# A change to a kernel

A Trainium2 kernel in raw Bass. Each change is traced through the code before it is run; then its result is given, and at the end why.

## The inputs

The reference program's inputs, by name, type and shape:

~~~text
x: float32 [2, 512, 1024]
ctx_4096: float32 [2, 1024, 1024]
g_xattn: float32 [1]
g_ffn: float32 [1]
L0_xattn_x1_scale: float32 [1]
L0_xattn_x1_zp: float32 [1]
L0_xattn_x2_scale: float32 [1]
L0_xattn_x2_zp: float32 [1]
L0_ffn_router_w: float32 [1024, 16]
L0_ffn_router_b: float32 [16]
L0_ffn_router_bias: float32 [16]
L0_ffn_ew1: float32 [16, 1024, 256]
L0_ffn_eb1: float32 [16, 256]
L0_ffn_ew2: float32 [16, 1024, 256]
L0_ffn_eb2: float32 [16, 256]
L0_ffn_ew3: float32 [16, 256, 1024]
L0_ffn_eb3: float32 [16, 1024]
L0_ffn_sw1: float32 [1024, 512]
L0_ffn_sb1: float32 [512]
L0_ffn_sw2: float32 [1024, 512]
L0_ffn_sb2: float32 [512]
L0_ffn_sw3: float32 [512, 1024]
L0_ffn_sb3: float32 [1024]
~~~

## The kernel

This version passes the check below. Parts that the changes do not touch are left out, as marked.

~~~python
import concourse.bass as bass
from concourse import mybir
from contextlib import ExitStack
F32, F16, BF16, I32 = mybir.dt.float32, mybir.dt.float16, mybir.dt.bfloat16, mybir.dt.int32
ALU = mybir.AluOpType
ACT = mybir.ActivationFunctionType
AX = mybir.AxisListType.X
P = 128
B, S, D = 2, 512, 1024
KC = D // P
NT = B * S // P
TB = NT // B
E, INTER = 16, 256
GROUPS = 4
SI = 2 * INTER
SC = SI // P
HC = INTER // P
TOPK = 2
MAXT = E + (TOPK * NT * P - E) // P
# ... lines 20 to 26 left out
WS = 16.0
HS = 0.25
UPS = XS * WS
DNS = HS * WS
GS = 16.0
SELV = 4.0
EPS = 1e-5
BIG = 1e30
# ... lines 35 to 44 stand in the diff
            return es.enter_context(nc.sbuf_tensor(name, shape, dt))
        sems = {}
        def sem(name):
            sems[name] = es.enter_context(nc.semaphore(name))
            return sems[name]
        X = sb("X", [P, NT, D], F32)
        areaT = sb("areaT", [P, 8192], F32)
        area2 = sb("area2", [P, 4096], F32)
        ring = sb("ring", [P, 4, D], F32)
        rows = sb("rows", [P, 2, D], F32)
        areaQ = sb("areaQ", [P, 3072], F32)
        wrow = sb("wrow", [P, 2, 2 * D], F16)
        areaW = sb("areaW", [P, 8192], F32)
        SW3 = sb("SW3", [P, 2, SC, D], F16)
        areaH = sb("areaH", [P, 2048], F32)
        SA = sb("SA", [P, 2, S], F32)
# ... lines 61 to 65 left out
        XT = view(areaT, 0, 8192, F16, "p (h k t) -> p h k t", h=2, k=KC)
# ... lines 67 to 69 left out
        SW = view(areaW, 0, 8192, F16, "p (h k n) -> p h k n", h=2, k=KC)
# ... lines 71 to 74 left out
        W3S = [view(areaT, 4096 + 2048 * i, 2048, F16, "p (h c n) -> p h c n", h=2, c=HC) for i in range(2)]
        W3F = wrow[:, :, :].rearrange("p a n -> p (a n)").bitcast(F32).rearrange("p (c n) -> p c n", c=HC)
        W12S = [view(areaW, 4096 * i, 4096, F16, "p (h k n) -> p h k n", h=2, k=KC) for i in range(2)]
        XG = [view(area2, 1024 * i, 1024, F16, "p (h n) -> p h n", h=2) for i in range(2)]
        XGT = [view(area2, 2048 + 1024 * i, 1024, F16, "p (h k t) -> p h k t", h=2, k=KC) for i in range(2)]
        HF = [view(areaH, 256 * i, 256, F32) for i in range(2)]
        HSP = [view(areaH, 512 + 256 * i, 256, F16, "p (h n) -> p h n", h=2) for i in range(2)]
        HTS = [view(areaH, 1024 + 256 * i, 256, F16, "p (h c t) -> p h c t", h=2, c=HC) for i in range(2)]
        BS = sb("BS", [64, SI + D], F16)
        SEL = sb("SEL", [64, 3, P], F16)
        SELQ = sb("SELQ", [64, COLS], F32)
        RW32 = sb("RW32", [P, KC, E], F32)
        RW = sb("RW", [P, KC, 2, E], F16)
# ... lines 88 to 94 left out
        lnB = sb("lnB", [P, NT], F32)
        lnR = sb("lnR", [P, NT], F32)
        lnV = sb("lnV", [P, NT], F32)
        mhalf = sb("mhalf", [P, TB], F32)
# ... lines 99 to 104 stand in the diff
        iota = sb("iota", [P, P], F32)
        pcol = sb("pcol", [P, 8], F32)
        desc = sb("desc", [P, E], F32)
        TI = sb("TI", [P, COLS], I32)
        tok1 = sb("tok1", [P, 2], I32)
        RI = sb("RI", [P, MAXT + 1], I32)
        row1 = sb("row1", [P, 2], I32)
        GT = sb("GT", [P, MAXT + 1], F32)
# ... lines 113 to 116 left out
        CVS = sb("CVS", [P, 2, 2 * NT], F16)
        PS = es.enter_context(nc.psum_tensor("PS", [P, 8, 512], F32))
# ... lines 119 to 145 left out
        big = small(1024)
        GE = big[:, 0:2 * NT * 33].rearrange("p (j t a) -> p j t a", j=2, a=33)
        OB = view(areaQ, ofs[0] - 1024, 1024, F16, "p (j t s) -> p j t s", j=2, t=NT)
        OA = SA[:, :, :].rearrange("p a n -> p (a n)")[:, 0:768].bitcast(F16).rearrange("p (n w a) -> p n w a", w=3, a=32)
# ... lines 150 to 152 left out
        x_in = [sem(f"x_in{i}") for i in range(NT)]
        ring_in = [sem(f"ring_in{i}") for i in range(4)]
        sw1_in = [sem(f"sw1_in{i}") for i in range(4)]
        small_in, bias_in = sem("small_in"), sem("bias_in")
        consts, ident_rdy, v_chain = sem("consts"), sem("ident_rdy"), sem("v_chain")
        coef1, tanh_rdy, mv_rdy, rstd_rdy = sem("coef1"), sem("tanh_rdy"), sem("mv_rdy"), sem("rstd_rdy")
        var_eps = sem("var_eps")
        y_relu, y_rnd, q1_T = sem("y_relu"), sem("y_rnd"), sem("q1_T")
        q1_rdy = [sem("q1_rdy0"), sem("q1_rdy1")]
        r1_rdy, x_r1, x_ct, coef2 = sem("r1_rdy"), sem("x_r1"), sem("x_ct"), sem("coef2")
        sw_scaled, sw_lo2 = sem("sw_scaled"), sem("sw_lo2")
        c_relu, c_rnd, q2_rdy = sem("c_relu"), sem("c_rnd"), sem("q2_rdy")
        sw_hi, sw_lo = sem("sw_hi"), sem("sw_lo")
        r1_done, r1_read, col_done, col_read = sem("r1_done"), sem("r1_read"), sem("col_done"), sem("col_read")
        at_done, at_read = sem("at_done"), sem("at_read")
        ln_xs, ln_hi, ln_lo = sem("ln_xs"), sem("ln_hi"), sem("ln_lo")
        split_out = [sem("split_out0"), sem("split_out1")]
        tk_T, tk_hi, tk_lo = sem("tk_T"), sem("tk_hi"), sem("tk_lo")
        rw_hi, rw_lo, bs_zero, bs_hi, bs_lo = sem("rw_hi"), sem("rw_lo"), sem("bs_zero"), sem("bs_hi"), sem("bs_lo")
        su_done, su_silu, su_hf, su_hi, su_lo = sem("su_done"), sem("su_silu"), sem("su_hf"), sem("su_hi"), sem("su_lo")
        sd_done, sd_read, sd_copied, sd_sum = sem("sd_done"), sem("sd_read"), sem("sd_copied"), sem("sd_sum")
        lg_done, lg_read, lg_sub, lg_exp = sem("lg_done"), sem("lg_read"), sem("lg_sub"), sem("lg_exp")
        m_rdy, rank_done, rank_read = sem("m_rdy"), sem("rank_done"), sem("rank_read")
        lc_rdy, sum_in, gt_rdy = sem("lc_rdy"), sem("sum_in"), sem("gt_rdy")
        el_rdy, slot_rdy, ti_done, ti_rdy = sem("el_rdy"), sem("slot_rdy"), sem("ti_done"), sem("ti_rdy")
        gathers, tok_rdy, tok_in = sem("gathers"), sem("tok_rdy"), [sem("tok_in0"), sem("tok_in1")]
        w12_in, w3_in = [sem("w12_in0"), sem("w12_in1")], [sem("w3_in0"), sem("w3_in1")]
        w12_hi, w12_lo = [sem("w12_hi0"), sem("w12_hi1")], [sem("w12_lo0"), sem("w12_lo1")]
        w3_hi, w3_lo = [sem("w3_hi0"), sem("w3_hi1")], [sem("w3_lo0"), sem("w3_lo1")]
        sel_rdy = sem("sel_rdy")
        xg_T, xg_hi, xg_lo = sem("xg_T"), sem("xg_hi"), sem("xg_lo")
# ... lines 184 to 189 stand in the diff
                  + [("ctx", 1, k) for k in range(KC)] + [("sw3", 0, c) for c in range(SC)])
        RING_AT = {c: r for r, c in enumerate(CHUNKS)}
        def arrived(eng, r):
            eng.wait_ge(ring_in[r % 4], 16 * (r // 4 + 1))
        def consumed(r):
            kind, b, k = CHUNKS[r]
            if kind == "ctx":
                return q2_rdy, b * KC + k + 1
            if kind == "sw" and k >= KC // 2:
                return sw_lo2, k - KC // 2 + 1
            return sw_lo, (k if kind == "sw" else KC // 2 + k) + 1
        def tile_count(eng):
            return eng.value_load(ntiles[0:1, 0:1], min_val=MINT, max_val=MAXT)
        def loads_before(eng, t):
            return eng.value_load(LC[0:1, bass.ds(t, 1)], min_val=1, max_val=MAXT)
        @block.sync
        def _(sp):
            scalars = (x1_scale, x1_zp, x2_scale, x2_zp, g_xattn, g_ffn)
            for i in range(TB):
                sp.dma_start(X[:, i, :], x_t[i]).then_inc(x_in[i], 16)
                for n in range(2 * i, min(2 * i + 2, len(scalars))):
                    sp.dma_start(sc6[:, n:n + 1], scalars[n].partition_broadcast(P)).then_inc(small_in, 16)
            def load_chunk(r):
                kind, b, k = CHUNKS[r]
# ... lines 214 to 220 left out
                else:
                    sp.dma_start(ring[:, r % 4, :].rearrange("p (w n) -> p w n", w=2)[:, 0, :], sw1[rs, :])\
                        .then_inc(sw1_in[r % 4], 16)
                    sp.dma_start(ring[:, r % 4, SI:2 * SI], sw2[rs, :]).then_inc(ring_in[r % 4], 16)
# ... lines 225 to 227 left out
            for q in (0, 32):
                sp.dma_start(areaH[q:q + E, 0:INTER], eb1[:, :]).then_inc(bias_in, 16)
                sp.dma_start(areaH[q:q + E, INTER:SI], eb2[:, :]).then_inc(bias_in, 16)
                sp.dma_start(areaH[q:q + E, SI:SI + D], eb3[:, :]).then_inc(bias_in, 16)
                sp.dma_start(areaH[q + E:q + E + 1, SI:SI + D], sb3.rearrange("(a n) -> a n", a=1)).then_inc(bias_in, 16)
# ... lines 233 to 240 left out
            for i in range(TB, NT):
                sp.dma_start(X[:, i, :], x_t[i]).then_inc(x_in[i], 16)
# ... lines 243 to 257 left out
            def expert_of(t):
                return sp.value_load(EL[0:1, bass.ds(t, 1)], min_val=0, max_val=E - 1)
            def load_up(e, j):
                for w, lo in ((ew1, 0), (ew2, INTER)):
                    sp.dma_start(W12F[j][:, :, lo:lo + INTER],
                                 w[bass.ds(e, 1), :, :].rearrange("o (k p) n -> p (o k) n", p=P)).then_inc(w12_in[j], 16)
            def load_down(e, j):
# ... lines 265 to 275 stand in the diff
            load_up(expert_of(0), 0)
# ... lines 277 to 282 stand in the diff
                store_sum(i)
            sp.wait_ge(lc_rdy, 1)
            n = tile_count(sp)
            def step(a, j):
                first = isinstance(a, int) and a == 0
                loads = loads_before(sp, a)
                e_up, loads_up = expert_of(a + 2), loads_before(sp, a + 2)
                with sp.If(loads_up > loads):
                    sp.wait_ge(w12_lo[j], 4 * loads)
                    load_up(e_up, j)
                e_down = expert_of(a + 1)
                if first:
                    sp.wait_ge(w3_lo[0], 2)
                    load_down(e_down, 1)
                else:
                    loads_last, loads_down = loads_before(sp, a - 1), loads_before(sp, a + 1)
                    with sp.If(loads_down > loads_last):
                        sp.wait_ge(w3_lo[j], 2 * loads)
                        sp.sem_inc(w3_free, 1)
                        sp.wait_ge(w3_lo[1 - j], 2 * loads_last)
                        load_down(e_down, 1 - j)
            step(0, 0)
            step(1, 1)
            with sp.Fori(1, MINT // 2) as it:
# ... lines 307 to 321 stand in the diff
            nc.gpsimd.memset(SEL[:, 2, :], 0.0).then_inc(bs_zero, 1)
            nc.gpsimd.memset(idf[:, :], 0.0).then_inc(consts, 1)
            nc.gpsimd.memset(idh[:, :], 0.0).then_inc(consts, 1)
            nc.gpsimd.memset(tri[:, :], 1.0).then_inc(consts, 1)
            nc.gpsimd.memset(onesb[:, :], 1.0).then_inc(consts, 1)
            nc.gpsimd.memset(onesh[:, :], 1.0).then_inc(consts, 1)
            nc.gpsimd.iota(iota[:, :], pattern=[[1, P]], base=0, channel_multiplier=0,
                           allow_small_or_imprecise_dtypes=True).then_inc(consts, 1)
            nc.gpsimd.iota(pcol[:, :], pattern=[[P, 8]], base=0, channel_multiplier=1,
# ... lines 331 to 350 left out
            def lo_chunk(k):
                pool.wait_ge(sw_scaled, k - KC // 2 + 1)
                nc.gpsimd.tensor_tensor(SW[:, 1, k, :], ring[:, RING_AT["sw", 0, k] % 4, :], SW[:, 0, k, :],
                                        ALU.subtract).then_inc(sw_lo2, 1)
            for b in range(B):
# ... lines 356 to 364 left out
                for i in range(b * TB + 1, b * TB + TB):
                    pool.wait_ge(x_r1, i + 1)
                    nc.gpsimd.tensor_tensor(X[:, i, :], X[:, i, :], CT, ALU.add).then_inc(x_ct, 1)
# ... lines 368 to 376 left out
            def gather(t, j):
                pool.wait_ge(tok_rdy, t + 1)
                pool.sem_inc(gathers, 1)
                pool.indirect_dma_start(out=XG[j].rearrange("p h n -> p (h n)"), out_offset=None,
                                        in_=split_dram[:, :],
                                        in_offset=bass.IndirectOffsetOnAxis(tok1[:, j:j + 1], 0)).then_inc(tok_in[j], 16)
            pool.wait_ge(at_done, NT)
            pool.wait_ge(split_out[0], 16 * NT // 2)
            pool.wait_ge(split_out[1], 16 * NT // 2)
# ... lines 386 to 410 stand in the diff
            step(1, 1)
            with pool.Fori(1, MINT // 2) as it:
                step(2 * it, 0)
# ... lines 414 to 425 stand in the diff
            act.wait_ge(small_in, 96)
            nc.scalar.activation(cf[:, 0:2], sc6[:, 4:6], ACT.Tanh).then_inc(tanh_rdy, 1)
            def relu_x(i):
                act.wait_ge(coef1, i // TB + 1)
# ... lines 430 to 433 left out
                nc.scalar.activation(rows[:, i % 2, :], X[:, i, :], ACT.Relu, bias=lnB[:, i:i + 1],
                                     scale=lnA[:, i:i + 1]).then_inc(y_relu, 1)
            def evac_q1(i):
                act.wait_ge(q1_T, 2 * i + 1)
                nc.scalar.activation(Q1T[:, i % TB, 0:4, :].rearrange("p k t -> p (k t)"),
                                     PS[:, 2, :], ACT.Identity, bias=cf[:, 10:11]).then_inc(q1_rdy[0], 1)
            def relu_ctx(b, k):
                r = RING_AT["ctx", b, k]
                arrived(act, r)
                nc.scalar.activation(ring[:, r % 4, :], ring[:, r % 4, :], ACT.Relu, bias=sc6[:, 3:4],
                                     scale=cf[:, 2:3]).then_inc(c_relu, 1)
            def hi_chunk(kind, k):
# ... lines 446 to 450 left out
                nc.scalar.activation(dst, ring[:, r % 4, :], ACT.Copy, scale=WS).then_inc(sw_hi, 1)
                if kind == "sw" and k >= KC // 2:
                    nc.scalar.activation(ring[:, r % 4, :], ring[:, r % 4, :], ACT.Copy, scale=WS).then_inc(sw_scaled, 1)
# ... lines 454 to 458 left out
            def ln_hi_row(i):
# ... lines 460 to 464 left out
                nc.scalar.activation(rows[:, i % 2, :], X[:, i, :], ACT.Identity, bias=lnB[:, i:i + 1],
                                     scale=lnA[:, i:i + 1]).then_inc(ln_xs, 1)
# ... lines 467 to 469 left out
                nc.scalar.activation(wrow[:, i % 2, 0:D], rows[:, i % 2, :], ACT.Copy).then_inc(ln_hi, 1)
            def tk_lo_evac(i):
                act.wait_ge(tk_T, 2 * i + 2)
                nc.scalar.activation(XT[:, 1, :, i * P:(i + 1) * P], bank16(3), ACT.Copy).then_inc(tk_lo, 1)
            def su_act(u):
# ... lines 475 to 477 left out
                nc.scalar.activation(SA[:, u % 2, :], PS[:, 4 + 2 * (u % 2), :], ACT.Silu,
                                     bias=sbT[:, 0, u % SC:u % SC + 1], scale=1.0 / UPS).then_inc(su_silu, 1)
# ... lines 480 to 536 left out
            def split_up(loads, j):
                act.wait_ge(w12_in[j], 32 * loads)
                for q in range(4):
                    nc.scalar.activation(W12S[j][:, 0, 2 * q:2 * q + 2, :], W12F[j][:, 2 * q:2 * q + 2, :], ACT.Copy,
                                         scale=WS).then_inc(w12_hi[j], 1)
# ... lines 542 to 544 left out
            def tokens_low(t, j):
                act.wait_ge(xg_T, 2 * t + 2)
                nc.scalar.activation(XGT[j][:, 1, :, :], bank16(3), ACT.Copy).then_inc(xg_lo, 1)
            def tokens_of(t, j):
                nc.scalar.activation(tok1[:, j:j + 1], TI[:, bass.ds(t, 1)], ACT.Copy).then_inc(tok_rdy, 1)
            def copy_shared(i):
# ... lines 551 to 555 left out
                nc.scalar.activation(rows[:, i % 2, :].rearrange("p (h n) -> p h n", h=2), PS[:, pb:pb + 2, :],
                                     ACT.Copy, scale=cf[:, 11:12]).then_inc(sd_copied, 1)
            for i in range(TB - 1):
                copy_shared(i)
            for j in range(2):
                act.sem_inc(w12_hi[j], 4)
                act.sem_inc(w3_hi[j], 2)
# ... lines 563 to 567 left out
            act.wait_ge(el_rdy, 1)
            select(0, 0)
            tokens_low(0, 0)
            def split_down(loads, j):
# ... lines 572 to 577 stand in the diff
            def step(a, j):
                first = isinstance(a, int) and a == 0
                second = isinstance(a, int)
                if not first:
                    loads_next, loads_last = loads_before(act, a + 1), loads_before(act, a - 1)
                if not second:
                    loads, loads_two = loads_before(act, a), loads_before(act, a - 2)
                act.wait_ge(xg_T, 2 * a + 2)
                tokens_of(a + 2, j)
                tokens_low(a + 1, 1 - j)
                if first:
                    split_up(1, 1)
                else:
                    with act.If(loads_next > loads_last):
                        split_up(loads_next, 1 - j)
                act.wait_ge(up_done, a + 1)
                nc.scalar.activation(HF[j], PS[:, 4 + j, 0:INTER], ACT.Silu, scale=1.0 / UPS).then_inc(h_silu, 1)
                act.wait_ge(h_prod, a + 1)
                nc.scalar.activation(HSP[j][:, 0, :], HF[j], ACT.Copy, scale=HS / UPS).then_inc(h_hi, 1)
                if second:
                    split_down(1, j)
                else:
# ... lines 600 to 612 stand in the diff
            with act.Fori(1, MINT // 2) as it:
                step(2 * it, 0)
# ... lines 615 to 623 stand in the diff
            def link(ins):
                chain[0] += 1
                ins.then_inc(v_chain, 1)
                dve.wait_ge(v_chain, chain[0])
            v = nc.vector
            norms = [0]
            def bn(i):
                for h in range(2):
                    ins = v.bn_stats(stats[:, i, 6 * h:6 * h + 6], X[:, i, h * 512:(h + 1) * 512])
                link(ins)
                v.bn_aggr(mv[:, i, :], stats[:, i, :]).then_inc(mv_rdy, 1)
            def coefs(lo, n, scale_ap, scale, off_ap):
                sl = slice(lo, lo + n)
# ... lines 637 to 650 left out
            def round_x(i):
                dve.wait_ge(y_relu, i + 1)
                v.tensor_scalar(rows[:, i % 2, :], rows[:, i % 2, :], QMAX, ROUND, ALU.min, ALU.add).then_inc(y_rnd, 1)
# ... lines 654 to 661 left out
            def lo_chunk(kind, k):
                r = RING_AT[kind, 0, k]
                dve.wait_ge(sw_hi, (k if kind == "sw" else KC + k) + 1)
                W = SW if kind == "sw" else SW3
                v.scalar_tensor_tensor(W[:, 1, k, :], ring[:, r % 4, :], WS, W[:, 0, k, :], ALU.mult,
                                       ALU.subtract).then_inc(sw_lo, 1)
            def row_terms(b):
                dve.wait_ge(r1_done, b + 1)
                v.tensor_scalar(r1[:, :], PS[:, 2, 0:TB], cf[:, 7:8], None, ALU.mult).then_inc(r1_rdy, 1)
# ... lines 671 to 709 left out
            def su_dve(u):
# ... lines 711 to 714 left out
                v.scalar_tensor_tensor(HT[:, 1, u % SC, :], SA[:, u % 2, :], HS / UPS, HT[:, 0, u % SC, :], ALU.mult,
                                       ALU.subtract).then_inc(su_lo, 1)
            def sd_evac(i):
                dve.wait_ge(sd_done, i + 1)
                pb = SD_BANK[i]
                Xi = X[:, i, :].rearrange("p (h n) -> p h n", h=2)
                v.scalar_tensor_tensor(Xi, PS[:, pb:pb + 2, :], cf[:, 11:12], Xi, ALU.mult, ALU.add)\
                    .then_inc(sd_read, 1)
            def small_work():
                dve.wait_ge(bs_hi, 2)
                v.scalar_tensor_tensor(BS[32:64, 0:SI], areaH[32:64, 0:SI], UPS / SELV, BS[32:64, 0:SI], ALU.mult,
                                       ALU.subtract).then_inc(bs_lo, 1)
                v.scalar_tensor_tensor(BS[32:64, SI:], areaH[32:64, SI:SI + D], DNS / SELV, BS[32:64, SI:], ALU.mult,
                                       ALU.subtract).then_inc(bs_lo, 1)
# ... lines 729 to 734 stand in the diff
                link(v.tensor_tensor(lnR[0:64, 0:1], lnR[0:64, 0:1], lnR[0:64, 1:2], ALU.add))
                v.tensor_scalar(SEL[:, 2, :], onesh[0:64, :], lnR[0:64, 0:1], SELV, ALU.mult, ALU.mult)\
                    .then_inc(bs_lo, 1)
            def bc(ap, n):
# ... lines 739 to 741 left out
            def top1(onehot, val, tmp, n):
                link(v.tensor_reduce(m8, val, AX, ALU.max))
                link(v.tensor_tensor(tmp, val, bc(m8, n), ALU.is_equal))
                link(v.tensor_tensor(tmp, tmp, over_tiles(desc[:, E - n:E], n), ALU.mult))
                link(v.tensor_reduce(m8, tmp, AX, ALU.max))
                link(v.tensor_tensor(onehot, over_tiles(desc[:, E - n:E], n), bc(m8, n), ALU.is_equal))
            def route():
# ... lines 749 to 756 left out
                v.tensor_tensor(lg, lg, bc(m8, E), ALU.subtract).then_inc(lg_sub, 1)
# ... lines 758 to 785 left out
            def place():
# ... lines 787 to 825 left out
                link(v.tensor_scalar(ef[:, 40:73], iota[:, 0:33], float(P), None, ALU.mult))
# ... lines 827 to 829 left out
                                     ef[:, 40:73].unsqueeze(1).to_broadcast([P, 2 * NT, 33]), ALU.is_ge))
                af = aa.rearrange("p j t -> p (j t)")
                bf = bb.rearrange("p j t -> p (j t)")
                link(v.tensor_reduce(af, G, AX, ALU.add))
# ... lines 834 to 839 stand in the diff
                tk = pcol[:, 0:NT].unsqueeze(2).to_broadcast([P, NT, 32])
                for c in range(2):
                    o = OA[:, c * NT:(c + 1) * NT, 0, :]
                    link(v.scalar_tensor_tensor(o, tk, -float(T), o, ALU.add, ALU.mult))
                v.tensor_tensor(OB.rearrange("p j t s -> p (j t) s"), bf.unsqueeze(2).to_broadcast([P, 2 * NT, P]),
                                iota[:, :].unsqueeze(1).to_broadcast([P, 2 * NT, P]), ALU.is_equal).then_inc(slot_rdy, 1)
            def count_loads():
                pad = 32
                sums = [big[:, 0:pad + COLS], big[:, 128:128 + pad + COLS]]
                expert, load = big[:, 256:256 + COLS], big[:, 320:320 + COLS]
                nt = big[:, 384:385]
                link(v.memset(big[:, 0:256], 0.0))
# ... lines 852 to 863 left out
            v.reciprocal(cf[:, 3:4], sc6[:, 0:1]).then_inc(v_chain, 1)
# ... lines 865 to 920 left out
            tk_hi_evac(NT - 1)
            route()
            for c in range(SC):
                su_dve(SC + c)
# ... lines 925 to 930 stand in the diff
                    dve.wait_ge(w12_hi[j], 4 * loads + q + 1)
                    ks = slice(2 * q, 2 * q + 2)
                    v.scalar_tensor_tensor(W12S[j][:, 1, ks, :], W12F[j][:, ks, :], WS, W12S[j][:, 0, ks, :], ALU.mult,
                                           ALU.subtract).then_inc(w12_lo[j], 1)
            def tokens_high(t, j):
                dve.wait_ge(xg_T, 2 * t + 1)
                v.tensor_copy(XGT[j][:, 0, :, :], bank16(2)).then_inc(xg_hi, 1)
# ... lines 938 to 952 stand in the diff
                first = isinstance(a, int) and a == 0
                second = isinstance(a, int)
                if not first:
                    loads_next, loads_last = loads_before(dve, a + 1), loads_before(dve, a - 1)
                if not second:
# ... lines 958 to 966 stand in the diff
                    with dve.If(loads_next > loads_last):
                        split_up(loads_next, 1 - j)
                dve.wait_ge(h_silu, a + 1)
                v.tensor_tensor(HF[j], PS[:, 4 + j, INTER:2 * INTER], HF[j], ALU.mult).then_inc(h_prod, 1)
                dve.wait_ge(h_hi, a + 1)
                v.scalar_tensor_tensor(HSP[j][:, 1, :], HF[j], HS / UPS, HSP[j][:, 0, :], ALU.mult,
                                       ALU.subtract).then_inc(h_lo, 1)
                if second:
                    split_down(1, j)
                else:
                    with dve.If(loads > loads_two):
                        split_down(loads, j)
            step(0, 0)
            step(1, 1)
            with dve.Fori(1, MINT // 2) as it:
                step(2 * it, 0)
# ... lines 983 to 991 stand in the diff
            pe.wait_ge(ident_rdy, 3)
            def transpose_q1(i):
                pe.wait_ge(y_rnd, i + 1)
                for h in range(2):
                    if i:
                        pe.wait_ge(q1_rdy[h], i)
                    for k in range(4):
                        last = nc.tensor.transpose(PS[:, 2 + h, k * P:(k + 1) * P],
                                                   rows[:, i % 2, (4 * h + k) * P:(4 * h + k + 1) * P], idf[:, :])
                    last.then_inc(q1_T, 1)
            def attention(b):
# ... lines 1003 to 1006 left out
                for j in range(TB):
                    for k in range(KC):
                        last = mm(PS[:, 2, j:j + 1], Q1T[:, j, k, :], onesb[:, 0:1], start=(k == 0), stop=(k == KC - 1))
                last.then_inc(r1_done, 1)
# ... lines 1011 to 1016 left out
                for k in range(KC):
                    pe.wait_ge(q2_rdy, KC * b + k + 1)
                    for h in range(2):
                        last = mm(PS[:, 6 + h, :], onesb[:, :], Q2[:, k, h * 512:(h + 1) * 512], start=(k == 0),
                                  stop=(k == KC - 1))
                    if k == KC - 1:
                        last.then_inc(col_done, 1)
                    for i in (lo, lo + 1):
                        last = product(i, 0, k)
                        last = product(i, 1, k)
                        if k == KC - 1:
                            last.then_inc(at_done, 1)
                pe.wait_ge(r1_rdy, b + 1)
                for i in (lo + 2, lo + 3):
                    if i == lo + 3:
                        pe.wait_ge(at_read, lo + 1)
                    for h in range(2):
                        for k in range(KC):
                            last = product(i, h, k)
                    last.then_inc(at_done, 1)
            def transpose_tokens(i):
# ... lines 1038 to 1044 left out
                for k in range(KC):
                    last = nc.tensor.transpose(bank16(2)[:, k, :], wrow[:, i % 2, k * P:(k + 1) * P], idh[:, :])
# ... lines 1047 to 1050 left out
                for k in range(KC):
                    last = nc.tensor.transpose(bank16(3)[:, k, :], wrow[:, i % 2, D + k * P:D + (k + 1) * P], idh[:, :])
                last.then_inc(tk_T, 1)
            def shared_up(half, c, w):
# ... lines 1055 to 1057 left out
                for k in range(KC):
                    for n, (wp, xp) in enumerate(((0, 0), (0, 1), (1, 0))):
                        last = mm(PS[:, 4 + 2 * (c % 2) + w, :], SW[:, wp, k, w * SI + c * P:w * SI + (c + 1) * P],
# ... lines 1061 to 1063 left out
            def shared_down(tile):
                pb, i = SD_BANK[tile], tile % TB
                for h in range(2):
                    hs = slice(h * 512, (h + 1) * 512)
# ... lines 1068 to 1071 left out
                    last = mm(PS[:, pb + h, :], SEL[:, 2, :], BS[:, SI + h * 512:SI + (h + 1) * 512], start=False,
                              stop=True)
                last.then_inc(sd_done, 1)
            def router():
                pe.wait_ge(rw_lo, 1)
                pe.wait_ge(at_read, NT)
                for i in range(NT):
                    o = PS[:, 7, i * 2 * E:(i + 1) * 2 * E]
                    for k in range(KC):
                        mm(o, XT[:, 0, k, i * P:(i + 1) * P], RW[:, k, :, :].rearrange("p h e -> p (h e)"),
                           start=(k == 0), stop=False)
                        last = mm(o[:, 0:E], XT[:, 1, k, i * P:(i + 1) * P], RW[:, k, 0, :], start=False,
                                  stop=(k == KC - 1))
                last.then_inc(lg_done, 1)
# ... lines 1086 to 1127 left out
            mm(PS[:, 7, 0:P], onesh[:, :], Mf, start=True, stop=True)
            mm(PS[:, 7, P:2 * P], tri[:, :], Mf, start=True, stop=True).then_inc(rank_done, 1)
            pe.wait_ge(su_lo, 2 * SC)
            for i in range(TB - 1):
                shared_down(TB + i)
            pe.wait_ge(slot_rdy, 1)
            for n in range(2 * NT):
# ... lines 1135 to 1143 stand in the diff
                for h in range(2):
                    if not (isinstance(t, int) and t == 0):
                        pe.wait_ge(xg_hi if h == 0 else xg_lo, t)
                    for k in range(KC):
                        last = nc.tensor.transpose(bank16(2 + h)[:, k, :], XG[par][:, h, k * P:(k + 1) * P], idh[:, :])
                    last.then_inc(xg_T, 1)
            transpose_gathered(0, 0, 16)
# ... lines 1151 to 1156 stand in the diff
                loads = loads_before(pe, a)
# ... lines 1158 to 1172 stand in the diff
                pe.wait_ge(sel_rdy, a + 1)
                if not (known and a < 2):
                    pe.wait_ge(h_prod, a - 1)
                for k in range(KC):
                    for n, (xp, wp) in enumerate(((0, 0), (0, 1), (1, 0))):
                        mm(PS[:, 4 + j, :], XGT[j][:, xp, k, :], W12S[j][:, wp, k, :], start=(k == 0 and n == 0),
# ... lines 1179 to 1197 stand in the diff
                step(2 * it, 0)
# ... lines 1199 to 1207 stand in the diff
        "L0_ffn_sb2", "L0_ffn_sw3", "L0_ffn_sb3"]
_OUTS = [((2, 512, 1024), "float32")]
def kernel(**inputs):
    import numpy as _np
# ... lines 1212 to 1216 left out
    for name in _INS:
        a = _np.ascontiguousarray(inputs[name])
        arrays[f"in_{name}_dram"] = a
        args.append(nc.dram_tensor(f"in_{name}_dram", a.shape, _mybir.dt.from_np(a.dtype), kind="ExternalInput").ap())
    for i, (shape, dtype) in enumerate(_OUTS):
# ... lines 1222 to 1227 left out
~~~

## The check

Each version is built for the chip and then run in the instruction-level simulator with its race detector on. The run must end, and the outputs must be finite and agree with the reference within bounds. A version can fail by a data race, a semaphore race, a deadlock, NaN or inf, wrong values, a read of memory that it has not written, or a refusal by the build. The simulator fills memory that was never written with NaN and refuses most reads of bytes that still belong to an earlier tile.

## Change 1, to the kernel above

~~~diff
--- before.py
+++ after.py
@@ -35,10 +35,9 @@
 def build(nc, x, ctx_in, g_xattn, g_ffn, x1_scale, x1_zp, x2_scale, x2_zp, router_w, router_b, router_bias,
           ew1, eb1, ew2, eb2, ew3, eb3, sw1, sb1, sw2, sb2, sw3, sb3, out):
     x_t = x.rearrange("b (t p) d -> (b t) p d", p=P)
-    out_t = out.rearrange("b (t p) d -> (b t) p d", p=P)
     split_dram = nc.dram_tensor("split_dram", [NT * P, 2 * D], F16, kind="Internal").ap()
+    out_rows = out.rearrange("b s d -> (b s) d")
     T = NT * P
-    sum_dram = nc.dram_tensor("sum_dram", [T + P, D], F32, kind="Internal").ap()
     es = ExitStack()
     with es:
         def sb(name, shape, dt):
@@ -99,6 +98,8 @@
         r1 = sb("r1", [P, TB], F32)
         idf = sb("idf", [P, P], F32)
         idh = sb("idh", [P, P], F16)
+        rown = sb("rown", [P, P], F16)
+        lack = sb("lack", [P, 2, 32], F16)
         onesb = sb("onesb", [P, P], BF16)
         onesh = sb("onesh", [P, P], F16)
         tri = sb("tri", [P, P], F16)
@@ -184,6 +185,7 @@
         up_done, h_silu, h_prod, h_hi, h_lo = sem("up_done"), sem("h_silu"), sem("h_prod"), sem("h_hi"), sem("h_lo")
         hT_done, hT_rdy, dn_done, y_rdy = sem("hT_done"), sem("hT_rdy"), sem("dn_done"), sem("y_rdy")
         w3_free = sem("w3_free")
+        lack_first, spare_done = sem("lack_first"), sem("spare_done")
         row_rdy, y_out, out_done = sem("row_rdy"), sem("y_out"), sem("out_done")
         block = es.enter_context(nc.Block())
         CHUNKS = ([("ctx", 0, k) for k in range(KC)] + [("sw", 0, k) for k in range(KC)]
@@ -265,11 +267,10 @@
                 sp.dma_start(W3F[:, :, :],
                              ew3[bass.ds(e, 1), :, :].rearrange("o (c p) n -> p (o c) n", p=P)).then_inc(w3_in[j], 16)
             def store_sum(i):
-                sp.dma_start(sum_dram[i * P:(i + 1) * P, :], X[:, i, :]).then_inc(sum_in, 16)
+                sp.dma_start(out_rows[i * P:(i + 1) * P, :], X[:, i, :]).then_inc(sum_in, 16)
             for i in range(TB):
                 sp.wait_ge(sd_read, i + 1)
                 store_sum(i)
-            sp.dma_start(sum_dram[T:T + P, :], X[:, 0, :]).then_inc(sum_in, 16)
             sp.wait_ge(sw_lo, KC // 2 + SC)
             sp.wait_ge(el_rdy, 1)
             sp.wait_ge(su_done, 2 * SC)
@@ -277,6 +278,7 @@
             sp.wait_ge(split_out[0], 16 * NT // 2)
             sp.wait_ge(split_out[1], 16 * NT // 2)
             load_down(expert_of(0), 0)
+            sp.wait_ge(gathers, 2)
             load_up(expert_of(1), 1)
             for i in range(TB, NT):
                 sp.wait_ge(sd_sum, i - TB + 1)
@@ -307,15 +309,12 @@
                 step(2 * it, 0)
                 step(2 * it + 1, 1)
             with sp.Fori(MINT // 2, STEPS // 2) as it:
-                with sp.If(2 * it <= n):
+                with sp.If(2 * it < n):
                     step(2 * it, 0)
-                with sp.If(2 * it + 1 <= n):
+                with sp.If(2 * it + 1 < n):
                     step(2 * it + 1, 1)
+            sp.wait_ge(sum_in, 16 * NT)
             sp.wait_ge(y_out, 16 * n)
-            for i in range(2):
-                half = slice(i * T // 2, (i + 1) * T // 2)
-                sp.dma_start(out.rearrange("b s d -> (b s) d")[half, :], sum_dram[half, :]).then_inc(out_done, 16)
-            sp.wait_ge(out_done, 32)
         @block.gpsimd
         def _(pool):
             nc.gpsimd.memset(areaH[0:64, 0:SI + D], 0.0).then_inc(bs_zero, 1)
@@ -386,25 +385,28 @@
             def add_shared(i):
                 pool.wait_ge(sd_copied, i + 1)
                 nc.gpsimd.tensor_tensor(X[:, TB + i, :], X[:, TB + i, :], rows[:, i % 2, :], ALU.add).then_inc(sd_sum, 1)
-            for i in range(TB - 1):
-                add_shared(i)
+            add_shared(0)
+            add_shared(1)
             gather(0, 0)
             gather(1, 1)
-            add_shared(TB - 1)
+            add_shared(2)
+            add_shared(3)
             def scatter(t, j):
                 pool.wait_ge(y_rdy, t + 1)
                 pool.sem_inc(gathers, 1)
                 if not (isinstance(t, int) and t == 0):
                     pool.wait_ge(y_out, 16 * t)
                     pool.sem_inc(gathers, 1)
-                pool.indirect_dma_start(out=sum_dram[:, :], out_offset=bass.IndirectOffsetOnAxis(row1[:, j:j + 1], 0),
+                pool.indirect_dma_start(out=out_rows[:, :], out_offset=bass.IndirectOffsetOnAxis(row1[:, j:j + 1], 0),
                                         in_=rows[:, j, :], in_offset=None, compute_op=ALU.add).then_inc(y_out, 16)
             def step(a, j):
                 gather(a + 2, j)
                 if not (isinstance(a, int) and a == 0):
                     if isinstance(a, int) and a == 1:
-                        pool.wait_ge(sum_in, 16 * (NT + 1))
+                        pool.wait_ge(sum_in, 16 * NT)
                     scatter(a - 1, 1 - j)
+            def last_step(a, j):
+                scatter(a - 1, 1 - j)
             pool.wait_ge(lc_rdy, 1)
             n = tile_count(pool)
             step(0, 0)
@@ -414,12 +416,18 @@
                 step(2 * it + 1, 1)
             with pool.Fori(MINT // 2, STEPS // 2) as it:
                 with pool.If(2 * it <= n):
-                    step(2 * it, 0)
+                    with pool.If(2 * it < n):
+                        step(2 * it, 0)
+                    with pool.If(2 * it >= n):
+                        last_step(2 * it, 0)
                 with pool.If(2 * it + 1 <= n):
-                    step(2 * it + 1, 1)
-            pool.wait_ge(tok_in[0], 16 * ((n >> 1) + 2))
+                    with pool.If(2 * it + 1 < n):
+                        step(2 * it + 1, 1)
+                    with pool.If(2 * it + 1 >= n):
+                        last_step(2 * it + 1, 1)
+            pool.wait_ge(tok_in[0], 16 * (((n + 1) >> 1) + 1))
             pool.sem_inc(gathers, 1)
-            pool.wait_ge(tok_in[1], 16 * (((n + 1) >> 1) + 1))
+            pool.wait_ge(tok_in[1], 16 * ((n >> 1) + 1))
             pool.sem_inc(gathers, 1)
         @block.scalar
         def _(act):
@@ -572,6 +580,14 @@
                 act.wait_ge(w3_in[j], 16 * loads)
                 for q in range(HC):
                     nc.scalar.activation(W3S[j][:, 0, q, :], W3F[:, q, :], ACT.Copy, scale=WS).then_inc(w3_hi[j], 1)
+            def last_step(a, j):
+                if not (isinstance(a, int) and a < 2):
+                    act.wait_ge(y_out, 16 * a - 16)
+                nc.scalar.activation(row1[:, 1 - j:2 - j], RI[:, bass.ds(a - 1, 1)], ACT.Copy).then_inc(row_rdy, 1)
+                act.wait_ge(dn_done, a)
+                act.wait_ge(row_rdy, a)
+                nc.scalar.activation(rows[:, 1 - j, :].rearrange("p (h n) -> p h n", h=2), PS[:, 0:2, :],
+                                     ACT.Copy, scale=GT[:, bass.ds(a - 1, 1)]).then_inc(y_rdy, 1)
             act.wait_ge(lc_rdy, 1)
             act.wait_ge(gt_rdy, 1)
             n = tile_count(act)
@@ -600,13 +616,7 @@
                     with act.If(loads > loads_two):
                         split_down(loads, j)
                 if not first:
-                    if not (isinstance(a, int) and a < 2):
-                        act.wait_ge(y_out, 16 * a - 16)
-                    nc.scalar.activation(row1[:, 1 - j:2 - j], RI[:, bass.ds(a - 1, 1)], ACT.Copy).then_inc(row_rdy, 1)
-                    act.wait_ge(dn_done, a)
-                    act.wait_ge(row_rdy, a)
-                    nc.scalar.activation(rows[:, 1 - j, :].rearrange("p (h n) -> p h n", h=2), PS[:, 0:2, :],
-                                         ACT.Copy, scale=GT[:, bass.ds(a - 1, 1)]).then_inc(y_rdy, 1)
+                    last_step(a, j)
                 select(a + 1, 1 - j)
             step(0, 0)
             step(1, 1)
@@ -615,9 +625,15 @@
                 step(2 * it + 1, 1)
             with act.Fori(MINT // 2, STEPS // 2) as it:
                 with act.If(2 * it <= n):
-                    step(2 * it, 0)
+                    with act.If(2 * it < n):
+                        step(2 * it, 0)
+                    with act.If(2 * it >= n):
+                        last_step(2 * it, 0)
                 with act.If(2 * it + 1 <= n):
-                    step(2 * it + 1, 1)
+                    with act.If(2 * it + 1 < n):
+                        step(2 * it + 1, 1)
+                    with act.If(2 * it + 1 >= n):
+                        last_step(2 * it + 1, 1)
         @block.vector
         def _(dve):
             chain = [0]
@@ -729,6 +745,7 @@
                 dve.wait_ge(rw_hi, 1)
                 v.scalar_tensor_tensor(RW[:, :, 1, :], RW32[:, :, :], WS, RW[:, :, 0, :], ALU.mult, ALU.subtract)\
                     .then_inc(rw_lo, 1)
+                link(v.tensor_scalar(rown[:, :], onesh[:, :], pcol[:, 0:1], None, ALU.mult))
                 link(v.tensor_scalar(sbT[:, 1, :], sbT[:, 1, :], UPS, None, ALU.mult))
                 link(v.tensor_scalar(lnR[0:64, 0:1], pcol[0:64, 0:1], float(E), None, ALU.is_equal))
                 link(v.tensor_scalar(lnR[0:64, 1:2], pcol[0:64, 0:1], float(32 + E), None, ALU.is_equal))
@@ -834,6 +851,8 @@
                 link(v.tensor_scalar(af, af, 1.0, -float(P), ALU.subtract, ALU.mult))
                 link(v.tensor_tensor(bf, pf, af, ALU.add))
                 link(v.tensor_tensor(OA[:, :, 0, :], G[:, :, 0:32], G[:, :, 1:33], ALU.subtract))
+                link(v.tensor_scalar(lack[:, 0, :], OA[:, 0, 0, :], -1.0, 1.0, ALU.mult, ALU.add))
+                link(v.tensor_tensor(lack[:, 0, :], lack[:, 0, :], OA[:, NT, 0, :], ALU.subtract))
                 for w in range(2):
                     link(v.tensor_tensor(OA[:, :, 1 + w, :], OA[:, :, 0, :],
                                          CVS[:, w, :].unsqueeze(2).to_broadcast([P, 2 * NT, 32]), ALU.mult))
@@ -925,6 +944,8 @@
             place()
             dve.wait_ge(ti_done, 1)
             v.tensor_scalar(TI[:, 0:32], PS[:, 7, 0:32], -1.0, float(T), ALU.min, ALU.add).then_inc(ti_rdy, 1)
+            v.scalar_tensor_tensor(lack[:, 1, :], PS[:, 7, 96:128], 0.0, lack[:, 0, :], ALU.is_equal, ALU.mult)\
+                .then_inc(lack_first, 1)
             count_loads()
             def split_up(loads, j):
                 for q in range(4):
@@ -938,15 +959,21 @@
             split_up(1, 0)
             link(v.tensor_scalar(GT[:, :], PS[:, 7, 32:64], 1.0 / (GS * DNS), None, ALU.mult))
             link(v.scalar_tensor_tensor(GT[:, :], PS[:, 7, 64:96], 1.0 / (GS * DNS), GT[:, :], ALU.mult, ALU.add))
-            own = big[:, 0:32]
-            link(v.tensor_scalar(own, PS[:, 7, 0:32], 0.0, pcol[:, 0:1], ALU.is_equal, ALU.mult))
-            v.scalar_tensor_tensor(RI[:, :], PS[:, 7, 0:32], float(T), own, ALU.add, ALU.add).then_inc(gt_rdy, 1)
+            empty, spare = big[:, 0:32], big[:, 32:64]
+            link(v.tensor_scalar(empty, PS[:, 7, 0:32], 0.0, None, ALU.is_equal))
+            dve.wait_ge(spare_done, 1)
+            link(v.scalar_tensor_tensor(spare, PS[:, 7, 128:160], -float(T), empty, ALU.add, ALU.mult))
+            v.scalar_tensor_tensor(RI[:, :], PS[:, 7, 0:32], float(T), spare, ALU.add, ALU.add).then_inc(gt_rdy, 1)
             tokens_high(0, 0)
             def split_down(loads, j):
                 for q in range(HC):
                     dve.wait_ge(w3_hi[j], 2 * loads + q + 1)
                     v.scalar_tensor_tensor(W3S[j][:, 1, q, :], W3F[:, q, :], WS, W3S[j][:, 0, q, :], ALU.mult,
                                            ALU.subtract).then_inc(w3_lo[j], 1)
+            def last_step(a, j):
+                dve.wait_ge(hT_done, a)
+                v.tensor_copy(HTS[1 - j].rearrange("p h c t -> p (h c t)"), PS[:, 6, 0:256].bitcast(F16))\
+                    .then_inc(hT_rdy, 1)
             dve.wait_ge(lc_rdy, 1)
             n = tile_count(dve)
             def step(a, j):
@@ -958,9 +985,7 @@
                     loads, loads_two = loads_before(dve, a), loads_before(dve, a - 2)
                 tokens_high(a + 1, 1 - j)
                 if not first:
-                    dve.wait_ge(hT_done, a)
-                    v.tensor_copy(HTS[1 - j].rearrange("p h c t -> p (h c t)"), PS[:, 6, 0:256].bitcast(F16))\
-                        .then_inc(hT_rdy, 1)
+                    last_step(a, j)
                 if first:
                     split_up(1, 1)
                 else:
@@ -983,9 +1008,15 @@
                 step(2 * it + 1, 1)
             with dve.Fori(MINT // 2, STEPS // 2) as it:
                 with dve.If(2 * it <= n):
-                    step(2 * it, 0)
+                    with dve.If(2 * it < n):
+                        step(2 * it, 0)
+                    with dve.If(2 * it >= n):
+                        last_step(2 * it, 0)
                 with dve.If(2 * it + 1 <= n):
-                    step(2 * it + 1, 1)
+                    with dve.If(2 * it + 1 < n):
+                        step(2 * it + 1, 1)
+                    with dve.If(2 * it + 1 >= n):
+                        last_step(2 * it + 1, 1)
         @block.tensor
         def _(pe):
             mm = nc.tensor.matmul
@@ -1135,9 +1166,11 @@
                 c, t = n // NT, n % NT
                 last = mm(PS[:, 7, 0:96], OB[:, c, t, :], OA[:, n, :, :].rearrange("p w a -> p (w a)"), start=(n == 0),
                           stop=(n == 2 * NT - 1))
-            last.then_inc(ti_done, 1)
+            mm(PS[:, 7, 96:128], tri[:, :], lack[:, 0, :], start=True, stop=True).then_inc(ti_done, 1)
             pe.wait_ge(sd_copied, 1)
             shared_down(NT - 1)
+            pe.wait_ge(lack_first, 1)
+            mm(PS[:, 7, 128:160], rown[:, :], lack[:, 1, :], start=True, stop=True).then_inc(spare_done, 1)
             pe.wait_ge(sd_copied, 2)
             def transpose_gathered(t, par, count):
                 pe.wait_ge(tok_in[par], count)
@@ -1151,6 +1184,30 @@
             pe.wait_ge(lc_rdy, 1)
             n = tile_count(pe)
             pe.wait_ge(sd_copied, TB)
+            def transpose_inner(a, j):
+                pe.wait_ge(h_hi, a)
+                pe.wait_ge(h_lo, a)
+                if not (isinstance(a, int) and a < 2):
+                    pe.wait_ge(hT_rdy, a - 1)
+                ht = PS[:, 6, 0:256].bitcast(F16).rearrange("p (n t) -> p n t", n=2 * HC)
+                for n in range(2 * HC):
+                    last = nc.tensor.transpose(ht[:, n, :], HSP[1 - j][:, n // HC, (n % HC) * P:(n % HC + 1) * P],
+                                               idh[:, :])
+                last.then_inc(hT_done, 1)
+            def down(a, j, loads_last):
+                pe.wait_ge(hT_rdy, a)
+                pe.wait_ge(w3_lo[1 - j], 2 * loads_last)
+                if not (isinstance(a, int) and a < 2):
+                    pe.wait_ge(y_rdy, a - 1)
+                for h in range(2):
+                    hs = slice(h * 512, (h + 1) * 512)
+                    for c in range(HC):
+                        for n, (hp, wp) in enumerate(((0, 0), (1, 0), (0, 1))):
+                            mm(PS[:, h, :], HTS[1 - j][:, hp, c, :], W3S[1 - j][:, wp, c, hs],
+                               start=(c == 0 and n == 0), stop=False)
+                    last = mm(PS[:, h, :], SEL[:, 1 - j, :], BS[:, SI + h * 512:SI + (h + 1) * 512], start=False,
+                              stop=True)
+                last.then_inc(dn_done, 1)
             def step(a, j):
                 known = isinstance(a, int)
                 first = known and a == 0
@@ -1158,15 +1215,7 @@
                 loads_last = 0 if first else loads_before(pe, a - 1)
                 transpose_gathered(a + 1, 1 - j, 8 * a + (16 if j == 0 else 24))
                 if not first:
-                    pe.wait_ge(h_hi, a)
-                    pe.wait_ge(h_lo, a)
-                    if not (known and a < 2):
-                        pe.wait_ge(hT_rdy, a - 1)
-                    ht = PS[:, 6, 0:256].bitcast(F16).rearrange("p (n t) -> p n t", n=2 * HC)
-                    for n in range(2 * HC):
-                        last = nc.tensor.transpose(ht[:, n, :], HSP[1 - j][:, n // HC, (n % HC) * P:(n % HC + 1) * P],
-                                                   idh[:, :])
-                    last.then_inc(hT_done, 1)
+                    transpose_inner(a, j)
                 pe.wait_ge(xg_hi, a + 1)
                 pe.wait_ge(xg_lo, a + 1)
                 pe.wait_ge(w12_lo[j], 4 * loads)
@@ -1179,19 +1228,11 @@
                            stop=False)
                 mm(PS[:, 4 + j, :], SEL[:, j, :], BS[:, 0:SI], start=False, stop=True).then_inc(up_done, 1)
                 if not first:
-                    pe.wait_ge(hT_rdy, a)
-                    pe.wait_ge(w3_lo[1 - j], 2 * loads_last)
-                    if not (known and a < 2):
-                        pe.wait_ge(y_rdy, a - 1)
-                    for h in range(2):
-                        hs = slice(h * 512, (h + 1) * 512)
-                        for c in range(HC):
-                            for n, (hp, wp) in enumerate(((0, 0), (1, 0), (0, 1))):
-                                mm(PS[:, h, :], HTS[1 - j][:, hp, c, :], W3S[1 - j][:, wp, c, hs],
-                                   start=(c == 0 and n == 0), stop=False)
-                        last = mm(PS[:, h, :], SEL[:, 1 - j, :], BS[:, SI + h * 512:SI + (h + 1) * 512], start=False,
-                                  stop=True)
-                    last.then_inc(dn_done, 1)
+                    down(a, j, loads_last)
+            def last_step(a, j):
+                loads_last = loads_before(pe, a - 1)
+                transpose_inner(a, j)
+                down(a, j, loads_last)
             step(0, 0)
             step(1, 1)
             with pe.Fori(1, MINT // 2) as it:
@@ -1199,9 +1240,15 @@
                 step(2 * it + 1, 1)
             with pe.Fori(MINT // 2, STEPS // 2) as it:
                 with pe.If(2 * it <= n):
-                    step(2 * it, 0)
+                    with pe.If(2 * it < n):
+                        step(2 * it, 0)
+                    with pe.If(2 * it >= n):
+                        last_step(2 * it, 0)
                 with pe.If(2 * it + 1 <= n):
-                    step(2 * it + 1, 1)
+                    with pe.If(2 * it + 1 < n):
+                        step(2 * it + 1, 1)
+                    with pe.If(2 * it + 1 >= n):
+                        last_step(2 * it + 1, 1)
 _INS = ["x", "ctx_4096", "g_xattn", "g_ffn", "L0_xattn_x1_scale", "L0_xattn_x1_zp", "L0_xattn_x2_scale",
         "L0_xattn_x2_zp", "L0_ffn_router_w", "L0_ffn_router_b", "L0_ffn_router_bias", "L0_ffn_ew1", "L0_ffn_eb1",
         "L0_ffn_ew2", "L0_ffn_eb2", "L0_ffn_ew3", "L0_ffn_eb3", "L0_ffn_sw1", "L0_ffn_sb1", "L0_ffn_sw2",
~~~

### Trace

1. The hunks, in order.
- `sum_dram` and `out_t` go, and `out_rows` views `out` as 1024 rows.
- New SBUF `rown` and `lack`. New semaphores `lack_first` and `spare_done`.
- SP: `store_sum` writes `out_rows`, the spare-row store goes, `sp.wait_ge(gathers, 2)` precedes `load_up(expert_of(1), 1)`, the tail runs steps only below `n`, and the final copy goes.
- Pool: `add_shared` and `gather` are reordered, the scatter targets `out_rows`, `sum_in` needs 16 * NT, `last_step` is added, and the `tok_in` totals change.
- ACT, DVE, PE: the tile-(a-1) work is factored into `last_step`, and step `n` is reduced to it.
- DVE: `rown`, two `lack` planes, and the `RI` formula.
- PE: two matmuls into bank 7, columns 96:128 and 128:160.

2. Is each new operand written before its first read? `rown` is written in `small_work` under `link`. Its reader, the spare matmul, waits `lack_first`, which a later DVE instruction raises. `lack[:, 0, :]` is written before `slot_rdy`, which PE awaits before its matmul. `lack[:, 1, :]` is written by the instruction carrying `lack_first`. The fp16 matmul operands hold integers up to 127, which are exact. Each DVE instruction has only one PSUM tensor: `PS[:, 7, 96:128]` with `lack`, `PS[:, 7, 128:160]` with `empty`, `PS[:, 7, 0:32]` with `spare`. These are legal.

3. Does an empty slot get a harmless row? With NT = 8, OA index n = j*8 + t, so indices 0 and NT are both choices for tokens 0..127. `lack[p, a]` is 1 when token p is not in tile a. It is computed while plane 0 is still a one-hot, before `OA[..., 0, :]` is overwritten with `tk` - T. A tile with an empty slot holds at most 127 tokens, so one of tokens 0..127 is lacking. If `tri` gives an exclusive count (its shaping is left out), `is_equal 0` times `lack` leaves the first lacking token s. `rown` then gives every partition s. For an empty slot, RI = 0 + T + (s - T) = s. For a filled slot, `empty` is 0 and RI is the token. MAXT = 16 + 2032 // 128 = 31, so the 32 columns match MAXT + 1.

4. All empty slots of a tile now name the same row s. The Trainium skill's DMA page warns that a repeated index in an accumulating scatter keeps the original plus exactly one addend. Every such addend is `GT` = 0 times a finite product, and row s is not a filled row of that tile. The original value survives whichever writer lands. Scatters are separated by `pool.wait_ge(y_out, 16 * t)`, and the first waits `sum_in` at 128, the total of eight stores. Values are sound.

5. Do the counts close at the tail? Take n = 16. Steps 0..15 run, then `last_step(16, 0)`. Gathers reach tile 17: 9 even and 9 odd. The waits are ((17 >> 1) + 1) = 9 and (16 >> 1) + 1 = 9. With n = 17, tiles 0..18 give 10 even and 9 odd, against (18 >> 1) + 1 = 10 and (17 >> 1) + 1 = 9. Both totals agree.

6. Does the last step have all its partners? At a = 16, PE needs `h_hi` 16, `h_lo` 16 and `hT_rdy` 15, all from earlier steps. It raises `hT_done` 16, DVE answers with `hT_rdy` 16, and PE runs `down` and raises `dn_done` 16. ACT waits that and raises `y_rdy` 16, and Pool scatters tile 15, the sixteenth scatter, so SP's `y_out` 16 * n is met. A middle trip, a = 5, executes the factored body in the former order: `transpose_inner`, up, `down`. No mutual wait appears.

7. Can the reordered Pool work deadlock? Pool now does adds 0 and 1, both gathers, then adds 2 and 3. `copy_shared` alternates two `rows` slots, so the copy of index 2 needs only the first add, and the copy of index 3 the second. Both precede `gather(0, 0)`. The `tok_rdy` producers for the first tiles and the waits of `copy_shared` are left out, but no printed line requires add 2 before a token copy. SP's wait on `gathers` 2 follows the load of expert 0, which the first split needs. No cycle is visible. Whether the load counters cause a load for padded tile n is in left-out lines; nothing printed shows one.

8. Which accesses now share bank 7? PE writes 0:96, then 96:128 with `ti_done`. DVE waits `ti_done` and reads 0:32 and 96:128, the latter raising `lack_first`. PE then runs `pe.wait_ge(lack_first, 1)` and writes 128:160, raising `spare_done`. Up to here the pairs are ordered: the `TI` read is ahead of the `lack` read in DVE's strict queue.

9. What orders the later DVE reads against that write? DVE continues: `count_loads()`, `split_up(1, 0)`, then
`link(v.tensor_scalar(GT[:, :], PS[:, 7, 32:64], ...))`,
`link(v.scalar_tensor_tensor(GT[:, :], PS[:, 7, 64:96], ...))`,
`link(v.tensor_scalar(empty, PS[:, 7, 0:32], ...))`,
and only then `dve.wait_ge(spare_done, 1)`. Three reads of bank 7 come before the wait. The write may start any time after `lack_first`, and PE has `shared_down(NT - 1)` ahead of it. The write is 128 output partitions wide, so all four quadrants coincide with the reads.

10. Could an indirect edge close it? The only foreign waits in between are in `split_up(1, 0)`, on `w12_hi[0]` from ACT. ACT's printed waits on PE that lie after the spare matmul begin with `xg_T`, in `tokens_low(0, 0)`, which follows `act.wait_ge(el_rdy, 1)`. A split of expert 0 placed before `tokens_low(0, 0)` could at most inherit `sd_done` from `shared_down(NT - 1)`, which PE issues before the spare matmul. If ACT's first split came after `tokens_low`, the order would exist. But `step(0, 0)` starts by splitting expert 1, and the printed lines between `tokens_low(0, 0)` and it hold only definitions and waits, so the first split must precede `tokens_low`. No edge remains.

11. The bytes differ: 128:160 against 0:96. The Trainium skill's PSUM page, however, makes the hazard bank × quadrant rather than address: a TensorE write beside a VectorE read at disjoint columns of one bank raises the collision error and gives wrong data. Before the change PE wrote nothing to bank 7 after `ti_done`, so these `GT` and `RI` reads were safe. In likely timing DVE waits for the weight load and the reads fall late, but timing is not an order.

12. Weighing: row selection, tail counts and partners close. The one open place is the spare matmul into bank 7 against the `GT` and `empty` reads, with `spare_done` awaited too late. A check that compares only bytes or actual overlap would let it by; one that treats an unordered bank access as a conflict stops here. The forecast is a data race through a PSUM bank conflict, with a pass as the rival.

Verdict before the run: it fails with a data race (chance of passing: 43 in 100).

### Result

The version failed with a data race.

~~~text
PsumBankConflict: PSUM bank conflict (core 0): DVE READ(PS) and the earlier PE WRITE(PS) both use PSUM bank 7, partitions 0-31, and nothing orders them: the earlier instruction is PE instruction #1156 and engine DVE is only synchronized with PE instructions through #1129.
Prior Instruction I-4343 :  PE Matmult wait:S[lack_first]>=1 out=[dt.float32@PS_set+3712:[[4096, 128], [1, 32]]] in=[dt.float16@lack_set+32:[[64, 128], [1, 32]], dt.float16@rown_set:[[128, 128], [1, 128]]] start_tensor_calc=True stop_tensor_calc=True tile_size=(128, 128) tile_position=(0, 0)  update:S[spare_done]++1
Current Instruction I-2525 : DVE TensorScalarPtr out=[dt.float32@GT_set:[[32, 128], [1, 32]]] in=[dt.float32@PS_set+3616:[[4096, 128], [1, 32]], 0.015625] op0=AluOpType.mult reverse0=False op1=AluOpType.bypass reverse1=False apply_transpose=False is_tensor_scalar_addr=False is_scalar_tensor_tensor=False is_tensor_tensor_scan=False negate_second_output=False  update:S[v_chain]++1
~~~

## Trying a fix

Step 9 found it, and step 11 gives the rule. I-4343 is the matmul into `PS[:, 7, 128:160]` at offset 3712. I-2525 is the `GT` read of `PS[:, 7, 32:64]` at 3616, issued before `dve.wait_ge(spare_done, 1)`. The next `GT` and `empty` reads have the same slip.

~~~diff
--- before.py
+++ after.py
@@ -958,9 +958,9 @@
                 v.tensor_copy(XGT[j][:, 0, :, :], bank16(2)).then_inc(xg_hi, 1)
             split_up(1, 0)
+            dve.wait_ge(spare_done, 1)
             link(v.tensor_scalar(GT[:, :], PS[:, 7, 32:64], 1.0 / (GS * DNS), None, ALU.mult))
             link(v.scalar_tensor_tensor(GT[:, :], PS[:, 7, 64:96], 1.0 / (GS * DNS), GT[:, :], ALU.mult, ALU.add))
             empty, spare = big[:, 0:32], big[:, 32:64]
             link(v.tensor_scalar(empty, PS[:, 7, 0:32], 0.0, None, ALU.is_equal))
-            dve.wait_ge(spare_done, 1)
             link(v.scalar_tensor_tensor(spare, PS[:, 7, 128:160], -float(T), empty, ALU.add, ALU.mult))
             v.scalar_tensor_tensor(RI[:, :], PS[:, 7, 0:32], float(T), spare, ALU.add, ALU.add).then_inc(gt_rdy, 1)
~~~

The moved wait puts all bank 7 reads from `GT` to `RI` behind the spare matmul, and `lack_first` already puts the matmul behind the two earlier reads. The printed waits show no cycle: PE needs `sd_copied` 1 and `lack_first`, and neither needs a DVE instruction after the new wait. The semaphore totals stay. What remains is what the first fault hid: repeated rows in one accumulating scatter, the exclusive count from `tri`, and the shortened tail. Chance of passing: 72 in 100.

The patched version passed the check.

The run confirms that the hoisted wait cures the fault, and that the repeated rows, the count from `tri` and the shortened tail that the forecast left open cause no failure on the check's inputs; the patched version was not run on a chip. The change stays whole. What goes is the freedom of the two `GT` reads and the `empty` read to run before the spare matmul ends. `count_loads` runs between the `lack_first` instruction and the moved wait and is partly left out; that it has no unordered access to bank 7 rests on the passing run.

## Why change 1 failed

The deciding rule, from the Trainium skill's PSUM page, counts bank and quadrant, so disjoint columns need an order too. In the passing kernel these reads stood safe because no printed later PE write reached bank 7 (`SD_BANK` is not printed).

On a chip (not run) an overlap raises `PSUM_COLLISION` and mostly spoils the read, by the PSUM page; likely timing may keep the two apart.

The trace in hindsight. The forecast was right. Step 9 decided it, with step 11 giving the bank rule.

Step 10 is false in "`step(0, 0)` starts by splitting expert 1": it first waits `xg_T`, then runs `tokens_of` and `tokens_low(1, 1)`, and splits fourth. "hold only definitions and waits" also misses `n = tile_count(act)`. The conclusion survives.

Left-out lines carry step 10's "only foreign waits" (`count_loads` is partly hidden), step 11's "PE wrote nothing to bank 7 after `ti_done`" (`SD_BANK` is hidden), step 7's slot waits and step 3's `tri`, which that step flags. The failing run settles that no hidden edge ordered the reads. It stopped before the tail; the patched version ran to the end and passed, so the counts of steps 5 and 6 closed for the tile count of the check's inputs; the run does not test other tile counts.

To carry over. When a change adds a late matmul into a PSUM bank that another engine still reads, list every access by another engine to the same quadrants of that bank. Check that each is ordered either before the matmul, here through the semaphore that releases it, or after it, here through its completion semaphore, whatever the columns.
